# A change to a kernel

A Trainium2 kernel in raw Bass for eight cores. Each change is traced through the code before it is run; then its result is given, and at the end why.

## The inputs

From the reference program:

~~~python
kernel_name = 'mk_seq_preln_d1_jaxref_1024_0ae864'
def setup_inputs(seed: int = 0):
    np.random.seed(seed)
    _w = jnp.asarray
    def _L0_attn_setup():
        import jax, jax.numpy as jnp
        import numpy as np
        D_MODEL = 1024
        SCALE = float(np.sqrt(D_MODEL))
        key = jax.random.key(seed)
        k1, k2, k3 = jax.random.split(key, 3)
        input_data = jax.random.normal(k1, (4, 2048, D_MODEL), dtype=jnp.float32)
        qk = jax.random.normal(k2, (D_MODEL, D_MODEL), dtype=jnp.float32) / SCALE
        ov = jax.random.normal(k3, (D_MODEL, D_MODEL), dtype=jnp.float32) / SCALE
        return {'input_data': input_data, 'qk': qk, 'ov': ov}
    _L0_attn_in = _L0_attn_setup()
    def _L0_ffn_setup():
        import jax, jax.numpy as jnp
        import numpy as np
        from jax import lax
        DIM = 1024
        N_EXPERTS = 16
        TOPK = 4
        N_GROUPS = 4
        TOPK_GROUPS = 2
        ROUTE_SCALE = 1.0
        INTER = 512
        SHARED_INTER = 2 * INTER
        def _gate(x, gate_w):
            T = x.shape[0]
            logits = x @ gate_w.T
            scores = jax.nn.softmax(logits.astype(jnp.float32), axis=-1)
            original_scores = scores
            g = scores.reshape(T, N_GROUPS, N_EXPERTS // N_GROUPS)
            group_scores = g.max(axis=-1)
            _, gidx = lax.top_k(group_scores, TOPK_GROUPS)
            gmask = jnp.zeros_like(group_scores).at[jnp.arange(T)[:, None], gidx].set(1.0)
            masked = (g * gmask[..., None]).reshape(T, N_EXPERTS)
            _, indices = lax.top_k(masked, TOPK)
            weights = jnp.take_along_axis(original_scores, indices, axis=1)
            weights = weights * ROUTE_SCALE
            return (weights.astype(x.dtype), indices)
        key = jax.random.key(seed)
        ks = jax.random.split(key, 8)
        s = lambda fan_in: 1.0 / np.sqrt(fan_in)
        return {'x': jax.random.normal(ks[0], (2, 1024, DIM), dtype=jnp.float32), 'gate_w': jax.random.normal(ks[1], (N_EXPERTS, DIM), dtype=jnp.float32) * s(DIM), 'w1': jax.random.normal(ks[2], (N_EXPERTS, DIM, INTER), dtype=jnp.float32) * s(DIM), 'w2': jax.random.normal(ks[3], (N_EXPERTS, INTER, DIM), dtype=jnp.float32) * s(INTER), 'w3': jax.random.normal(ks[4], (N_EXPERTS, DIM, INTER), dtype=jnp.float32) * s(DIM), 'ws1': jax.random.normal(ks[5], (DIM, SHARED_INTER), dtype=jnp.float32) * s(DIM), 'ws2': jax.random.normal(ks[6], (SHARED_INTER, DIM), dtype=jnp.float32) * s(SHARED_INTER), 'ws3': jax.random.normal(ks[7], (DIM, SHARED_INTER), dtype=jnp.float32) * s(DIM)}
    _L0_ffn_in = _L0_ffn_setup()
    _d = {
        "L0_attn_input_data": _L0_attn_in["input_data"],
        "L0_attn_qk": _L0_attn_in["qk"],
        "L0_attn_ov": _L0_attn_in["ov"],
        "L0_ffn_gate_w": _L0_ffn_in["gate_w"],
        "L0_ffn_w1": _L0_ffn_in["w1"],
        "L0_ffn_w2": _L0_ffn_in["w2"],
        "L0_ffn_w3": _L0_ffn_in["w3"],
        "L0_ffn_ws1": _L0_ffn_in["ws1"],
        "L0_ffn_ws2": _L0_ffn_in["ws2"],
        "L0_ffn_ws3": _L0_ffn_in["ws3"],
    }
    _x0 = _d["L0_attn_input_data"]
    _d["L0_attn_input_data"] = jax.random.normal(jax.random.fold_in(jax.random.key(seed), 1), (2, 8192, 1024), dtype=_x0.dtype)
    del _x0
    return _d
~~~

## The kernel

This version passes the check below. Parts that the changes do not touch are left out, as marked.

~~~python
import contextlib
import numpy as np
import concourse.bass as bass
import concourse.mybir as mybir
from concourse.bass_utils import run_bass_kernel_spmd
F32 = mybir.dt.float32
BF16 = mybir.dt.bfloat16
I32 = mybir.dt.int32
U32 = mybir.dt.uint32
AF = mybir.ActivationFunctionType
ALU = mybir.AluOpType
AX = mybir.AxisListType
D = 1024
SEQ = 8192
NSLOT = 16
NT = NSLOT * 128
NPANEL = 8
PKT = 8
# ... lines 19 to 24 left out
NTH = NT // TCH
GT = 16 * NSLOT
TOPK = 4
NTILE = (TOPK * NT + NEXP * 127) // 128
NROW = NTILE * 128
NW = NEXP * 128
WCOL = 12288
# ... lines 32 to 38 stand in the diff
    return STREAM[i % NSTR] + i // NSTR
TAB = {}
# ... lines 41 to 45 left out
JOBS = []
for _p in range(NPANEL):
    for _m in range(2 * _p, NSLOT):
        JOBS.append((_p, _m))
FIRST = [next(j for j, (p, m) in enumerate(JOBS) if p == q) for q in range(NPANEL)] + [len(JOBS)]
NUNIT = NSLOT + NPANEL * PKT
NQ = 32
NCONV = NEXP * WCOL // CVW
UNITS = [("own", k) for k in range(4)]
for _k in range(4):
    UNITS += [("own", 4 + _k), ("key", 2 * _k), ("key", 2 * _k + 1)]
NFRONT = len(UNITS)
UNITS += [("own", _k) for _k in range(8, NSLOT)] + [("key", _k) for _k in range(PKT, NPANEL * PKT)]
# ... lines 59 to 64 left out
TURNS = [n for n in range(NUNIT) if ON_PE[n]]
TURN_DMA = [n for n in range(NUNIT) if not ON_PE[n]]
def finish_at(m):
    return FIRST[m // 2] + m % 2 if m >= 2 else 14 + m
def attention_order():
# ... lines 70 to 93 left out
    def after(j):
        for m in range(NSLOT):
            d = j - finish_at(m)
            if d == 3:
                order.append(("fnorm", m))
            elif d == 4:
                order.append(("ftp", m))
            elif d == 5:
                order.append(("fov", m))
# ... lines 103 to 106 left out
    for j in range(len(JOBS)):
        order.append(("qk", j))
# ... lines 109 to 112 left out
        if j >= 2:
            order.append(("pv", j - 2))
        if 1 <= j < 9:
            order += [("q", 15 + 2 * j), ("qe", 15 + 2 * j)]
        while nu < NUNIT and UNIT_JOB[nu] <= j:
            order.append(("unit", nu))
# ... lines 119 to 124 left out
    j = len(JOBS)
    order += [("ll", j - 1), ("pt", j - 1), ("pv", j - 2)]
    after(j)
    order.append(("pv", j - 1))
# ... lines 129 to 141 stand in the diff
BANK = [use for use in ORDER if use[0] in ("tp", "ftp") or (use[0] == "q" and use[1] >= 16)]
BANK = [use for use in BANK if use[0] != "tp" or use[1] >= NFRONT]
STGB = [n % 5 if n < NFRONT else n % 3 for n in range(NUNIT)]
STGN = [STGB[:n + 1].count(STGB[n]) for n in range(NUNIT)]
STGP = [max([q for q in range(n) if STGB[q] == STGB[n]], default=-1) for n in range(NUNIT)]
QENG = ["A" if g < 16 or g % 2 == 0 else "V" for g in range(NQ)]
QA = [QENG[:g].count("A") for g in range(NQ + 1)]
QV = [QENG[:g].count("V") for g in range(NQ + 1)]
VBUF = [0, 1, 0, 1, 2, 0, 1, 2]
SUSERS = [(what, k) for what, k in ORDER if what in ("qk", "fov")]
SUIX = {use: i for i, use in enumerate(SUSERS)}
class Once:
# ... lines 154 to 156 left out
    def wait_ge(self, sem, value):
        if value > self.got.get(sem.name, 0):
            self.eng.wait_ge(sem, value)
            self.got[sem.name] = value
def _bcast(ap, inner):
    return bass.AP(ap.tensor, ap.offset, [list(ap.ap[0]), list(ap.ap[1]), [0, inner]])
def b3(a, inner):
    return a.rearrange("p (a b) -> p a b", b=inner)
def build_program():
    nc = bass.Bass("TRN2", target_bir_lowering=False)
    x_seq = nc.dram_tensor("x_seq", [SEQ, D], F32, kind="ExternalInput").ap()
    x_own = nc.dram_tensor("x_own", [NSLOT, 128, D], F32, kind="ExternalInput").ap()
# ... lines 169 to 180 left out
    with contextlib.ExitStack() as stk:
        def sem(name):
            return stk.enter_context(nc.semaphore(name))
# ... lines 184 to 195 left out
        STG2 = sb("STG2", [128, D], F32, attn)
        XOWNF = sb("XOWNF", [128, D], F32, attn)
        FT = sb("FT", [128, D], BF16, attn)
        MASKBB = sb("MASKBB", [128, 512], BF16, attn)
        def acc(m):
            return ACC[:, m * D:(m + 1) * D]
        def smc(c, n=1):
            return SM[:, c:c + n]
        def stg(n):
# ... lines 205 to 212 left out
        def lncell(n, k, count=1):
            at = [32, 40, 96, 104][n % 4] + k
            return SM[:, at:at + 1] if count == 1 else SM[:, at:at + 9:8]
        Q = sb("Q", [128, 8 * NT], BF16, attn)
# ... lines 217 to 225 left out
        PS_S = [ps("PS_SE", [128, 1024], F32, pan), ps("PS_SO", [128, 1024], F32, pan)]
# ... lines 227 to 232 left out
        consts_set, cv_done = sem("consts_set"), sem("cv_done")
        idb_in, mask_in, ovb_in = sem("idb_in"), sem("mask_in"), sem("ovb_in")
        qkb_in = [sem(f"qkb_in{i}") for i in range(4)]
        o_tp, o_ev = sem("o_tp"), sem("o_ev")
        s13_in, s2_in = [sem("s13_in0"), sem("s13_in1")], [sem("s2_in0"), sem("s2_in1")]
        x_ld = [sem(f"x_ld{i}") for i in range(5)]
        u_stat, u_scale, u_norm = sem("u_stat"), sem("u_scale"), sem("u_norm")
        xt_in = [sem(f"xt_in{i}") for i in range(8)]
        q_mm, q_evv, q_eva = sem("q_mm"), sem("q_evv"), sem("q_eva")
# ... lines 242 to 248 stand in the diff
        def kslice(buf, dch, lo, n):
            return KP[buf][:, dch * 1024 + lo: dch * 1024 + lo + n]
        def vslice(p, kt, lo, n):
# ... lines 252 to 257 stand in the diff
                return ROWS[:, (k % 4) * D:(k % 4 + 1) * D]
            return vslice(k // PKT, k % PKT, 0, 1024)
        def unit_cols(n):
            kind, k = UNITS[n]
            if kind == "own":
                at = ((k // 4) % 2) * 4096
                return b3(XLNT[:, at: at + 4096], 512)[:, :, (k % 4) * 128:(k % 4 + 1) * 128]
            kt = k % PKT
            return b3(KP[(k // PKT) % 2][:, :], 1024)[:, :, kt * 128:(kt + 1) * 128]
        def turn_out(n):
            return PSPT if n < NFRONT and n % 2 else PSTP
        def rows_free(w, k):
# ... lines 270 to 275 stand in the diff
        def q_taken(w, g):
# ... lines 277 to 280 left out
        def width(j):
            p, m = JOBS[j]
# ... lines 283 to 285 left out
        def last_job(m):
            return FIRST[m // 2] + m % 2
# ... lines 288 to 293 left out
        def bank_free(w, use):
# ... lines 295 to 298 left out
            elif what == "q":
# ... lines 300 to 302 left out
        def cols_free(w, n):
            kind, k = UNITS[n]
            if kind == "own":
                if k >= 8:
                    w.wait_ge(q_mm, 8 * (k // 4 - 1))
            elif k >= 2 * PKT:
                w.wait_ge(qk_done, FIRST[k // PKT - 1])
        def s_free(w, k):
            if k >= 2:
# ... lines 312 to 314 left out
                else:
                    w.wait_ge(f_add, n + 1)
        def att_sync(s):
            w = Once(s)
            def transpose(n):
                w.wait_ge(u_norm, n + 1)
# ... lines 321 to 325 left out
            for what, n in LOADS:
# ... lines 327 to 335 stand in the diff
                    src = x_own[k] if kind == "own" else x_seq[k * 128:(k + 1) * 128, :]
                    s.dma_start(stg(n), src).then_inc(x_ld[STGB[n]], 16)
        def att_gpsimd(g):
# ... lines 339 to 344 left out
            for q in range(4):
                cols = slice(q * 2048, (q + 1) * 2048)
                w.wait_ge(u_norm, 2 * q)
# ... lines 348 to 350 left out
            for what, k in ORDER:
# ... lines 352 to 354 left out
                elif what == "qk":
                    due += CONV_RATE[JOBS[k][0]] if k >= 2 else 0.0
                    while c < min(NCONV, int(due)):
                        w.wait_ge(qk_done, k + 1)
                        convert(g, c)
                        c += 1
                    if k == len(JOBS) - 4:
                        w.wait_ge(pv_done, FIRST[6])
                        g.dma_start(WS[0][:, 0:8192], w_img[NEXP][:, 0:8192]).then_inc(s13_in[0], 16)
                    elif k == len(JOBS) - 1:
                        w.wait_ge(u_norm, NUNIT)
                        g.dma_start(WS[0][:, 8192:WCOL], w_img[NEXP][:, 8192:WCOL]).then_inc(s2_in[0], 16)
                        w.wait_ge(qk_done, FIRST[7])
                        g.dma_start(WS[1][:, 0:8192], w_img[NEXP + 1][:, 0:8192]).then_inc(s13_in[1], 16)
        def convert(g, c):
            n, lo = c // 6, (c % 6) * CVW
            src = w_img[n][:, lo: lo + CVW]
            rows = slice(n * 128, (n + 1) * 128)
            dst = wb13[rows, lo: lo + CVW] if lo < 8192 else wb2[rows, lo - 8192: lo - 8192 + CVW]
            g.dma_start(dst, src).then_inc(cv_done, 16)
        def att_vector(v):
            w = Once(v)
            w.wait_ge(consts_set, 4)
            def unit(u):
                w.wait_ge(x_ld[STGB[u]], 16 * STGN[u])
                w.wait_ge(u_norm, u - 3)
                w.wait_ge(u_stat, 4 * u)
                v.bn_stats(BST[:, 0:6], stg(u)[:, 0:512]).then_inc(u_stat, 1)
                v.bn_stats(BST[:, 6:12], stg(u)[:, 512:1024]).then_inc(u_stat, 1)
                w.wait_ge(u_stat, 4 * u + 2)
                at = [32, 40, 96, 104][u % 4]
                v.bn_aggr(SM[:, at:at + 2], BST[:, :]).then_inc(u_stat, 1)
                w.wait_ge(u_stat, 4 * u + 3)
                v.tensor_scalar(lncell(u, NMEAN), lncell(u, MEAN), -1.0, None, ALU.mult).then_inc(u_stat, 1)
            def tp(n):
                w.wait_ge(o_tp, TURNS.index(n) + 1)
                cols_free(w, n)
                v.tensor_copy(unit_cols(n), b3(turn_out(n)[:, :], 128)).then_inc(o_ev, 1)
            def softmax(j):
                p, m = JOBS[j]
                par, ext = j % 2, width(j)
                S = PS_S[SUIX[("qk", j)] % 2]
                w.wait_ge(qk_done, j + 1)
                w.wait_ge(nm_done, j - 1)
                v.reduce_max(smc(C_NRM + par), S[:, 0:ext], axis=AX.X, negate=True).then_inc(mx_done, 1)
# ... lines 400 to 411 left out
            def ll(j):
                p, m = JOBS[j]
# ... lines 414 to 421 left out
            def pv(j):
                p, m = JOBS[j]
                w.wait_ge(pv_done, j + 1)
                if p == 0:
                    if m >= 10:
                        w.wait_ge(q_mm, NQ)
                    v.tensor_copy(acc(m), PS_PV[:, :]).then_inc(ac_done, 1)
                else:
                    w.wait_ge(ac_done, FIRST[p])
                    v.scalar_tensor_tensor(acc(m), acc(m), smc(C_ALPHA + j % 3), PS_PV[:, :],
                                           ALU.mult, ALU.add).then_inc(ac_done, 1)
            def fnorm(m):
                w.wait_ge(ll_done, last_job(m) + 1)
                w.wait_ge(f_norm, m - 1)
# ... lines 436 to 444 stand in the diff
                v.bn_stats(FST[:, 0:6], acc(m)[:, 0:512]).then_inc(f_bn, 1)
                v.bn_stats(FST[:, 6:12], acc(m)[:, 512:1024]).then_inc(f_bn, 1)
                w.wait_ge(f_bn, 3 * m + 2)
                v.bn_aggr(MV[:, 2 * m: 2 * m + 2], FST[:, :]).then_inc(f_bn, 1)
            for what, k in ORDER:
                if what == "unit":
                    unit(k)
                elif what == "te":
                    tp(k)
                elif what == "qe":
# ... lines 455 to 458 left out
                elif what == "qk":
                    softmax(k)
                elif what == "ll":
                    ll(k)
                elif what == "pv":
                    pv(k)
                elif what == "fnorm":
                    fnorm(k)
                elif what == "fov":
                    fov(k)
        def att_scalar(s):
            w = Once(s)
            w.wait_ge(consts_set, 4)
            def scales(u, count, before):
                w.wait_ge(u_stat, 4 * (u + count))
                s.activation(lncell(u, LNV, count), lncell(u, VAR, count), AF.Ln,
                             bias=CONST[:, 2:3]).then_inc(u_scale, 1)
                w.wait_ge(u_scale, before + 1)
                s.activation(lncell(u, RSTD, count), lncell(u, LNV, count), AF.Exp,
# ... lines 478 to 483 left out
            def norm(u):
# ... lines 485 to 489 left out
                elif k >= 4:
                    w.wait_ge(o_tp, UIX[("own", k - 4)] + 1)
                s.activation(unit_row(u), stg(u), AF.Identity, scale=lncell(u, RSTD),
                             bias=lncell(u, NMR)).then_inc(u_norm, 1)
# ... lines 494 to 505 left out
            def softmax(j):
                p, m = JOBS[j]
                par, ext = j % 2, width(j)
                S = PS_S[SUIX[("qk", j)] % 2]
# ... lines 510 to 525 left out
            def fnorm(m):
                w.wait_ge(ac_done, last_job(m) + 1)
                w.wait_ge(f_rl, m + 1)
                w.wait_ge(f_tp, m)
                w.wait_ge(u_norm, NFRONT)
                s.activation(FB[:, :], acc(m), AF.Identity, scale=smc(C_RL + m % 2)).then_inc(f_norm, 1)
            def ftp(m):
                w.wait_ge(f_tp, m + 1)
                w.wait_ge(f_mm, m)
                s.copy(FT[:, :], PSTP[:, :]).then_inc(f_tev, 1)
# ... lines 536 to 554 left out
        def att_tensor(t):
            w = Once(t)
            w.wait_ge(idb_in, 16)
            def tp(n):
                w.wait_ge(u_norm, n + 1)
# ... lines 560 to 567 left out
            def qproj(g):
# ... lines 569 to 576 left out
                for dch in range(8):
                    at = (sg % 2) * 4096 + dch * 512
# ... lines 579 to 581 left out
            def qk(j):
                p, m = JOBS[j]
                k = SUIX[("qk", j)]
                S = PS_S[k % 2]
# ... lines 586 to 599 left out
                ins.then_inc(qk_done, 1)
# ... lines 601 to 621 left out
            def ftp(m):
                w.wait_ge(f_norm, m + 1)
# ... lines 624 to 628 left out
            def fov(m):
# ... lines 630 to 639 left out
                ins.then_inc(f_mm, 1)
            for what, k in ORDER:
# ... lines 642 to 647 left out
                elif what == "pt":
                    pt(k)
                elif what == "pv":
                    pv(k)
                elif what == "ftp":
                    ftp(k)
                elif what == "fov":
# ... lines 655 to 665 left out
        XF = sb("XF", [128, 8 * NT], BF16)
# ... lines 667 to 670 left out
        XLO = sb("XLO", [128, 2048], BF16)
# ... lines 672 to 675 left out
        LOG = sb("LOG", [128, GT], F32)
        EXPS = sb("EXPS", [128, GT], F32)
        GSC = sb("GSC", [128, GT], F32)
        POSI = sb("POSI", [128, TOPK * NSLOT], I32)
# ... lines 680 to 686 stand in the diff
        WIXF, EI, TRIF = SCR[:, 0:2 * NTILE], SCR[:, 1280:1280 + NTILE], SCR[:, D + 128:D + 256]
        XRL = WB1[:, 6 * D:12 * D]
        HOTB, HOTJ, TOKV = WB1[:, 0:2048], WB1[:, 2048:2048 + 16 * NTILE], WB1[:, 3328:3328 + 32 * NTILE]
        GWF, POSF = SCR[:, D:D + 128], SCR[:, D:D + TOPK * NSLOT]
# ... lines 691 to 703 left out
        LOP = ps("LOP", [128, 1024], BF16, low)
# ... lines 705 to 715 left out
        NX = NTILE + NSH
        def tab(name):
            at, n = TAB[name]
# ... lines 719 to 723 left out
        def xfs(dch, m):
            at = (m // 4) * 4096 + dch * 512 + (m % 4) * 128
# ... lines 726 to 728 left out
        def xlo(lane):
            return XLO[:, lane * D:(lane + 1) * D]
# ... lines 731 to 738 left out
        def four(buf, m, n):
            return buf[:, (m % 4) * n:(m % 4) * n + n]
# ... lines 741 to 751 left out
        gw_in, tab_in = sem("gw_in"), sem("tab_in")
        gw_split, t_const = sem("gw_split"), sem("t_const")
        t_ln, t_norm, t_split = sem("t_ln"), sem("t_norm"), sem("t_split")
        t_hi, t_hiev, t_lo, t_loev = sem("t_hi"), sem("t_hiev"), sem("t_lo"), sem("t_loev")
        g_mm, g_log = sem("g_mm"), sem("g_log")
        r_step, r_log, r_exp, r_sel = sem("r_step"), sem("r_log"), sem("r_exp"), sem("r_sel")
        r_rank, r_pos, r_wix = sem("r_rank"), sem("r_pos"), sem("r_wix")
        xn_out, sh_out = [sem(f"xn_out{i}") for i in range(6)], sem("sh_out")
        hot_b, hot_j, tokv, sort_mm, tok_set = sem("hot_b"), sem("hot_j"), sem("tokv"), sem("sort_mm"), sem("tok_set")
        s_h1, s_h3, s_silu, s_mul = sem("s_h1"), sem("s_h3"), sem("s_silu"), sem("s_mul")
        s_y, z_ev = sem("s_y"), sem("z_ev")
        x_in = [sem(f"x_in{i}") for i in range(4)]
        w13_in = [sem(f"w13_in{i}") for i in range(4)]
        w2_in = [sem(f"w2_in{i}") for i in range(4)]
        x_tp, x_ev, h1_mm, h3_mm = sem("x_tp"), sem("x_ev"), sem("h1_mm"), sem("h3_mm")
        h_silu, h_mul, a_tp, a_ev = sem("h_silu"), sem("h_mul"), sem("a_tp"), sem("a_ev")
        y_mm, y_ev0, y_ev1 = sem("y_mm"), sem("y_ev0"), sem("y_ev1")
        xs_ev, as_ev, as_mm, z_mm = sem("xs_ev"), sem("as_ev"), sem("as_mm"), sem("z_mm")
        y_out = [sem(f"y_out{i}") for i in range(4)]
# ... lines 771 to 777 stand in the diff
            s.dma_start(TRIF, tabs[:, NTAB - 128:NTAB]).then_inc(tab_in, 16)
            for m in range(NSLOT):
# ... lines 780 to 792 left out
            for m in range(NSLOT):
                s.wait_ge(c_add, TOPK * m + TOPK)
                s.wait_ge(z_ev, 2 * m + 2)
                s.dma_start(out_d[m], acc(m)).then_inc(o_out[m % 4], 16)
            for q in range(4):
                s.wait_ge(o_out[q], 16 * NSLOT // 4)
        def ffn_gpsimd(g):
            w = Once(g)
            last = g.to_reg(NW - 1)
            g.memset(ONES[:, :], 1.0).then_inc(t_const, 1)
            w.wait_ge(tab_in, 32)
            g.dma_start(WBS[1][:, 8192:WCOL], w_img[NEXP + 1][:, 8192:WCOL]).then_inc(s2_in[1], 16)
            def rows(i):
                if i == 0:
                    w.wait_ge(tok_set, 1)
                    for q in range(6):
                        w.wait_ge(xn_out[q], 16 * ((NSLOT - q + 5) // 6))
                if i >= 4:
                    w.wait_ge(x_tp, i - 3)
                    w.wait_ge(x_in[i % 4], 16 * (i // 4))
                if i >= NTILE:
                    m = NFS + i - NTILE
                    g.dma_start(xin(i), xn_d[m * 128:(m + 1) * 128, :]).then_inc(x_in[i % 4], 16)
                    return
                j = tile_of(i)
                g.indirect_dma_start(xin(i), None, xn_d,
                                     bass.IndirectOffsetOnAxis(ap=TOK[:, j:j + 1], axis=0)).then_inc(x_in[i % 4], 16)
            def weights(i, name):
# ... lines 821 to 824 left out
                if i == 0:
                    w.wait_ge(s_h3, NHB)
# ... lines 827 to 829 left out
                elif i < 4:
                    w.wait_ge(s_h3, NHB) if name == "w13" else w.wait_ge(s_y, 2 * NFS)
# ... lines 832 to 845 left out
                ix = bass.IndirectOffsetOnAxis(ap=WIX[:, j:j + 1], axis=0)
# ... lines 847 to 855 left out
            for i in range(4):
                rows(i)
# ... lines 858 to 862 left out
            for i in range(NTILE):
                rows(i + 4)
# ... lines 865 to 868 left out
            rows(NTILE + 4)
            for q in range(4):
                w.wait_ge(y_out[q], 16 * ((NTILE - q + 3) // 4))
# ... lines 872 to 879 stand in the diff
                                     bass.IndirectOffsetOnAxis(ap=POSI[:, k * NSLOT + m:k * NSLOT + m + 1], axis=0)).then_inc(g_in[n % NG], 16)
        def ffn_vector(v):
# ... lines 882 to 884 left out
            v.tensor_copy(GW[:, 0:128], GWF).then_inc(gw_split, 1)
            w.wait_ge(gw_split, 1)
            v.tensor_sub(GW[:, 128:256], GWF, GW[:, 0:128]).then_inc(gw_split, 1)
# ... lines 888 to 890 left out
            v.tensor_copy(TRIB[:, :], TRIF).then_inc(t_const, 1)
            def split(m):
# ... lines 893 to 896 left out
                v.tensor_copy(xrow(m), scr(lane)).then_inc(t_split, 1)
# ... lines 898 to 903 stand in the diff
                              YP[:, (m % 2) * 512:(m % 2) * 512 + 16]).then_inc(g_log, 1)
            def mul(k):
                w.wait_ge(s_silu, k + 1)
                w.wait_ge(s_h3, k + 1)
                w.wait_ge(s_y, 8 * (k // 8 - 1))
                v.tensor_mul(APR[k // 8][:, (k % 8) * 512:(k % 8 + 1) * 512], sil(k),
                             H3[k % 2][:, :]).then_inc(s_mul, 1)
            c_done = 0
            def zadd(tt):
                for h in range(2):
                    if tt < NFS:
                        w.wait_ge(s_y, 2 * tt + h + 1)
                    else:
                        w.wait_ge(z_mm, 2 * (tt - NFS) + h + 1)
                    v.tensor_add(acc(tt)[:, h * 512:(h + 1) * 512], acc(tt)[:, h * 512:(h + 1) * 512],
                                 YP[:, h * 512:(h + 1) * 512]).then_inc(z_ev, 1)
            split(0)
# ... lines 921 to 930 stand in the diff
                nonlocal n
                i.then_inc(r_step, 1)
                n += 1
                w.wait_ge(r_step, n)
            rmax, rsum = ROWM[:, 0:NSLOT], ROWM[:, NSLOT:2 * NSLOT]
            w.wait_ge(g_log, NSLOT)
            step(v.reduce_max(rmax, b3(LOG[:, :], 16), axis=AX.X, negate=True))
            v.tensor_tensor(b3(LOG[:, :], 16), b3(LOG[:, :], 16), _bcast(rmax, 16), ALU.add).then_inc(r_log, 1)
            w.wait_ge(r_exp, 1)
            step(v.reduce_sum(rsum, b3(EXPS[:, :], 16), axis=AX.X))
# ... lines 941 to 947 stand in the diff
            wa4, wc4 = (spread(x, (16, NSLOT), (4, 4), (1, 4)) for x in (WA, WC))
# ... lines 949 to 951 left out
            step(v.tensor_tensor(WA, WA, WC, ALU.add))
# ... lines 953 to 978 stand in the diff
            step(v.reduce_sum(TE, b3(WA, 16), axis=AX.X))
# ... lines 980 to 986 stand in the diff
            step(v.reduce_sum(EI, b3(PROD[:, 0:16 * NTILE], 16), axis=AX.X))
# ... lines 988 to 991 left out
            step(i)
# ... lines 993 to 1000 stand in the diff
            step(v.tensor_tensor(b3(PROD[:, 0:TOPK * GT], GT), b3(ONEHOT[:, :], GT),
                                 spread(WC, (0, TOPK), (1, GT)), ALU.mult))
            step(v.reduce_sum(POSF, b3(PROD[:, 0:TOPK * GT], 16), axis=AX.X))
# ... lines 1004 to 1006 left out
            step(v.tensor_copy(JTF, JT))
# ... lines 1008 to 1015 stand in the diff
                v.tensor_tensor(b3(four(HOTB, m, 512), 128), spread(tab("i128"), (0, TOPK), (1, 128)),
                                spread(PMF[:, m:m + 1], (NSLOT, TOPK), (0, 128)), ALU.is_equal).then_inc(hot_b, 1)
                v.tensor_tensor(b3(four(HOTJ, m, 4 * NTILE), NTILE), spread(tab("i128"), (0, TOPK), (1, NTILE)),
                                spread(JTF[:, m:m + 1], (NSLOT, TOPK), (0, NTILE)), ALU.is_equal).then_inc(hot_j, 1)
# ... lines 1020 to 1027 stand in the diff
            v.tensor_copy(TOK[:, :], TOKF).then_inc(tok_set, 1)
            w.wait_ge(r_pos, 1)
# ... lines 1030 to 1037 stand in the diff
                v.tensor_copy(two(XT, i, 1024), XTP[:, :]).then_inc(x_ev, 1)
            def combine(upto):
                nonlocal c_done
                while c_done < min(upto, TOPK * NSLOT):
                    n = c_done
                    m, k = n // TOPK, n % TOPK
                    w.wait_ge(g_in[n % NG], 16 * (n // NG + 1))
                    w.wait_ge(z_ev, 2 * NFS if m < NFS else 2 * m + 2)
                    w.wait_ge(c_add, n)
                    v.scalar_tensor_tensor(acc(m), gbuf(n), CK[:, k * NSLOT + m:k * NSLOT + m + 1], acc(m),
                                           ALU.mult, ALU.add).then_inc(c_add, 1)
                    c_done += 1
            xev(0)
            for i in range(NIT + 1):
# ... lines 1052 to 1064 left out
                    w.wait_ge(y_out[(i - 1) % 4], 16 * ((i - 1) // 4))
                    v.tensor_copy(ys(i - 1)[:, 0:512], YP[:, 0:512]).then_inc(y_ev0, 1)
# ... lines 1067 to 1073 stand in the diff
            rstd = smc(C_RSTD, NSLOT)
            nmr = smc(C_NMR, NSLOT)
            s.activation(rstd, MV[:, 1:2 * NSLOT:2], AF.Ln, bias=CONST[:, 2:3]).then_inc(t_ln, 1)
            w.wait_ge(t_ln, 1)
            s.activation(rstd, rstd, AF.Exp, scale=CONST[:, 1:2]).then_inc(t_ln, 1)
            w.wait_ge(t_ln, 3)
# ... lines 1080 to 1087 stand in the diff
                at = (m // 4) * 4096
# ... lines 1089 to 1096 stand in the diff
                s.activation(sil(k), H1[k % 2][:, :], AF.Silu).then_inc(s_silu, 1)
            norm(0)
            for m in range(NSLOT):
# ... lines 1100 to 1107 stand in the diff
                w.wait_ge(hot_j, m + 1)
                w.wait_ge(sort_mm, m - 3)
                w.wait_ge(tab_in, 32)
# ... lines 1111 to 1117 stand in the diff
            def x_evict(q):
                w.wait_ge(x_tp, q + 1)
                w.wait_ge(h3_mm, last_item(q - 2) + 1)
                s.copy(two(XT, q, 1024), XTP[:, :]).then_inc(xs_ev, 1)
            for i in range(NIT + 1):
                if i > NTILE:
# ... lines 1124 to 1128 left out
                    s.copy(two(AT, i - 1, 512), ATP[:, :]).then_inc(as_ev, 1)
                if i < NIT:
                    w.wait_ge(h1_mm, i + 1)
                    w.wait_ge(h_mul, i - 1)
                    w.wait_ge(s_mul, NHB)
                    s.activation(sil(i), H1[i % 2][:, :], AF.Silu).then_inc(h_silu, 1)
                if 1 <= i <= NTILE:
                    w.wait_ge(y_mm, 2 * (i - 1) + 2)
                    w.wait_ge(y_out[(i - 1) % 4], 16 * ((i - 1) // 4))
                    s.copy(ys(i - 1)[:, 512:1024], YP[:, 512:1024]).then_inc(y_ev1, 1)
                if i + 1 < NIT and i + 1 >= NTILE and (i + 1 - NTILE) % 2 == 0:
                    x_evict(x_of(i + 1))
        def ffn_tensor(t):
            w = Once(t)
            w.wait_ge(gw_split, 2)
            def tp(m):
# ... lines 1145 to 1152 left out
                w.wait_ge(t_loev, m)
# ... lines 1154 to 1156 left out
                i.then_inc(t_lo, 1)
            def logits(m):
                lane = m % 2
                w.wait_ge(t_hiev, m + 1)
                w.wait_ge(t_loev, m + 1)
# ... lines 1162 to 1171 left out
            def shared_up(k):
                g, b = k // 8, k % 8
                half, ich = b // 4, b % 4
                w.wait_ge(s13_in[half], 16)
                w.wait_ge(t_hiev, 4 * g + 4)
                w.wait_ge(s_silu, k - 1)
                w.wait_ge(s_mul, k - 1)
                for ps_h, mm, off in ((H1[k % 2], s_h1, 0), (H3[k % 2], s_h3, 4096)):
                    for dch in range(8):
                        lo = off + dch * 512 + ich * 128
                        at = g * 4096 + dch * 512
                        i = t.matmul(ps_h[:, :], WBS[half][:, lo: lo + 128], XF[:, at: at + 512],
                                     start=(dch == 0), stop=(dch == 7))
                    i.then_inc(mm, 1)
            def shared_down(tt):
                g, q = tt // 4, tt % 4
                w.wait_ge(g_log, NSLOT)
                w.wait_ge(s_mul, 8 * g + 8)
                w.wait_ge(s2_in[0], 16)
                w.wait_ge(s2_in[1], 16)
                for h in range(2):
                    w.wait_ge(z_ev, 2 * (tt - 1) + h + 1)
                    for b in range(8):
                        lo = 8192 + (b % 4) * 1024 + h * 512
                        at = b * 512 + q * 128
                        i = t.matmul(YP[:, h * 512:(h + 1) * 512], APR[g][:, at: at + 128],
                                     WBS[b // 4][:, lo: lo + 512], start=(b == 0), stop=(b == 7))
                    i.then_inc(s_y, 1)
            def ranks():
                w.wait_ge(r_sel, 1)
                w.wait_ge(t_const, 2)
                w.wait_ge(t_loev, NSLOT)
                t.matmul(RANK[:, 0:GT], TRIB[:, :], SELB[:, :], start=True, stop=False)
                for m in range(NSLOT - 1):
                    t.matmul(RANK[:, (m + 1) * 16:GT], ONES[:, :],
                             spread(SELB[:, m * 16:m * 16 + 1], (0, NSLOT - 1 - m), (1, 16)),
                             start=False, stop=(m == NSLOT - 2))
                for m in range(NSLOT):
                    i = t.matmul(RANK[:, GT:GT + 16], ONES[:, :], SELB[:, m * 16:(m + 1) * 16],
                                 start=(m == 0), stop=(m == NSLOT - 1))
                i.then_inc(r_rank, 1)
            for m in range(NSLOT):
# ... lines 1214 to 1221 stand in the diff
                w.wait_ge(tokv, 2 * m + 2)
                for k in range(TOPK):
                    i = t.matmul(SORT, four(HOTB, m, 512)[:, k * 128:(k + 1) * 128],
# ... lines 1225 to 1241 stand in the diff
                w.wait_ge(xs_ev, i - NTILE)
                for dch in range(8):
# ... lines 1244 to 1255 left out
            def up(i):
# ... lines 1257 to 1260 left out
                w.wait_ge(s_silu, NHB)
                w.wait_ge(s_mul, NHB)
# ... lines 1263 to 1270 left out
            def z_down(i):
# ... lines 1272 to 1275 left out
                for h in range(2):
                    if half == 0:
                        w.wait_ge(y_ev1 if h else y_ev0, NTILE)
                        w.wait_ge(z_ev, 2 * (NFS + s - 1) + h + 1)
# ... lines 1280 to 1288 left out
            def down(i):
                w.wait_ge(a_ev, i + 1)
                w.wait_ge(w2_in[i % 4], 16 * (i // 4 + 1))
                w.wait_ge(z_ev, 2 * NFS)
# ... lines 1293 to 1327 left out
def kernel(L0_attn_input_data, L0_attn_qk, L0_attn_ov, L0_ffn_gate_w,
# ... lines 1329 to 1349 left out
    def put(name, rows):
        at, n = TAB[name]
# ... lines 1352 to 1378 left out
~~~

## The check

Each version is built for the chip and then run in the instruction-level simulator with its race detector on. The run must end, and the outputs must be finite and agree with the reference within bounds. A version can fail by a data race, a semaphore race, a deadlock, NaN or inf, wrong values, a read of memory that it has not written, or a refusal by the build. The simulator fills memory that was never written with NaN and refuses most reads of bytes that still belong to an earlier tile.

## Change 1, to the kernel above

~~~diff
--- before.py
+++ after.py
@@ -32,7 +32,7 @@
 CVW = 2048
 FAR = 65536.0
 NSTR = 4
-NFS = 8
+NFS = 0
 NSH = NSLOT - NFS
 STREAM = [sum((NTILE - q + NSTR - 1) // NSTR for q in range(r)) for r in range(NSTR)]
 def tile_of(i):
@@ -129,13 +129,18 @@
     for d in range(1, 6):
         after(j + d)
     return order
+OWN_IN = ["x", "q0", "x", "q0", "x", "q0", "x", "x", "x", "q8", "x", "q8", "q10", "x", "q8", "stg"]
+OWN_TURN = [OWN_IN[:m + 1].count(OWN_IN[m]) for m in range(NSLOT)]
+OWN_PREV = [max([q for q in range(m) if OWN_IN[q] == OWN_IN[m]], default=-1) for m in range(NSLOT)]
 def load_order():
     events = [((UNIT_JOB[n - 3] + 0.6 if n >= NFRONT + 3 else -2, 0, n), "load") for n in range(NUNIT)]
     for n in TURN_DMA:
         kind, k = UNITS[n]
         free = FIRST[k // PKT - 1] if kind == "key" and k >= 2 * PKT else 0
         events.append(((max(UNIT_JOB[n] + 0.5, free), 1, n), "turn"))
-    events += [((finish_at(m) + 4.2, 2, m), "own") for m in range(NSLOT)]
+    for m in range(NSLOT):
+        free = finish_at(OWN_PREV[m]) + 5.3 if OWN_PREV[m] >= 0 else 0
+        events.append(((max(free, min(finish_at(m) + 1.2, len(JOBS) - 3.5 + 0.5 * (m - 13))), 2, m), "own"))
     return [(what, at[2]) for at, what in sorted(events)]
 ORDER = attention_order()
 LOADS = load_order()
@@ -242,7 +247,8 @@
         qk_done, mx_done, nm_step, nm_done = sem("qk_done"), sem("mx_done"), sem("nm_step"), sem("nm_done")
         al_done, ex_done, ll_done = sem("al_done"), sem("ex_done"), sem("ll_done")
         pt_done, pt_ev, pv_done, ac_done = sem("pt_done"), sem("pt_ev"), sem("pv_done"), sem("ac_done")
-        f_in, f_rl, f_norm, f_mm, f_add = sem("f_in"), sem("f_rl"), sem("f_norm"), sem("f_mm"), sem("f_add")
+        f_rl, f_norm, f_mm, f_add = sem("f_rl"), sem("f_norm"), sem("f_mm"), sem("f_add")
+        f_in = {buf: sem(f"f_in_{buf}") for buf in ("x", "q0", "q8", "q10", "stg")}
         f_bn, f_tp, f_tev = sem("f_bn"), sem("f_tp"), sem("f_tev")
         def qsl(dch, lo, n):
             return Q[:, dch * NT + lo: dch * NT + lo + n]
@@ -252,6 +258,13 @@
             if VBUF[p] == 2:
                 return Q[:, kt * NT + lo: kt * NT + lo + n]
             return VP[VBUF[p]][:, kt * 1024 + lo: kt * 1024 + lo + n]
+        def own_row(m):
+            if OWN_IN[m] == "x":
+                return b3(XOWNF[:, :], 128)
+            if OWN_IN[m] == "stg":
+                return b3(STG2[:, :], 128)
+            at = int(OWN_IN[m][1:]) * 64
+            return b3(Q[:, :].bitcast(F32), NT // 2)[:, :, at:at + 128]
         def unit_row(n):
             kind, k = UNITS[n]
             if kind == "own":
@@ -270,6 +283,7 @@
             p = k // PKT
             if VBUF[p] == 2 and p < 6:
                 w.wait_ge(qk_done, FIRST[3] + 2)
+                w.wait_ge(f_add, 6)
             elif p >= 2:
                 last = max(q for q in range(p) if VBUF[q] == VBUF[p])
                 w.wait_ge(pv_done, FIRST[last + 1])
@@ -327,9 +341,17 @@
                 if what == "turn":
                     transpose(n)
                 elif what == "own":
-                    w.wait_ge(f_add, n)
                     w.wait_ge(u_norm, NFRONT)
-                    s.dma_start(XOWNF[:, :], x_own[n]).then_inc(f_in, 16)
+                    w.wait_ge(f_add, OWN_PREV[n] + 1)
+                    if OWN_IN[n] == "q0":
+                        w.wait_ge(qk_done, last_job(1) + 1)
+                    elif OWN_IN[n] == "q8":
+                        w.wait_ge(qk_done, last_job(9) + 1)
+                    elif OWN_IN[n] == "q10":
+                        w.wait_ge(qk_done, last_job(11) + 1)
+                    elif OWN_IN[n] == "stg":
+                        w.wait_ge(u_norm, NUNIT)
+                    s.dma_start(own_row(n), b3(x_own[n], 128)).then_inc(f_in[OWN_IN[n]], 16)
                 else:
                     kind, k = UNITS[n]
                     w.wait_ge(u_norm, STGP[n] + 1)
@@ -436,9 +458,9 @@
                 v.reciprocal(smc(C_RL + m % 2), smc(C_LL + m)).then_inc(f_rl, 1)
             def fov(m):
                 S = PS_S[SUIX[("fov", m)] % 2]
-                w.wait_ge(f_in, 16 * (m + 1))
+                w.wait_ge(f_in[OWN_IN[m]], 16 * OWN_TURN[m])
                 w.wait_ge(f_mm, m + 1)
-                v.tensor_add(acc(m), XOWNF[:, :], S[:, :]).then_inc(f_add, 1)
+                v.tensor_add(b3(acc(m), 128), own_row(m), b3(S[:, :], 128)).then_inc(f_add, 1)
                 w.wait_ge(f_add, m + 1)
                 w.wait_ge(f_bn, 3 * m)
                 w.wait_ge(u_stat, 4 * NUNIT if m >= 14 else 0)
@@ -680,7 +702,7 @@
         TOK = sb("TOK", [128, NTILE], I32)
         CK = sb("CK", [128, TOPK * NSLOT], F32)
         WIX = sb("WIX", [128, NTILE], I32)
-        MS, SELF, ONEHOT, SELB = LOG, EXPS, XLO[:, 0:TOPK * GT], XLO[:, 1024:1024 + GT]
+        MS, SELF2, ONEHOT, SELB = LOG, EXPS[:, :].bitcast(BF16), XLO[:, 0:TOPK * GT], XLO[:, 1024:1024 + GT]
         SMALL = XLO[:, 1280:2048].bitcast(F32)
         GMAX, GSEL = SMALL[:, 0:64], SMALL[:, 64:128]
         ROWM, EXPT = SMALL[:, 128:160], SMALL[:, 160:224]
@@ -771,7 +793,6 @@
         g_in, c_add = [sem(f"g_in{i}") for i in range(NG)], sem("c_add")
         o_out = [sem(f"o_out{i}") for i in range(4)]
         NHB = 2 * NFS
-        EARLY = 4
         def ffn_sync(s):
             s.dma_start(GWF, gwt_img).then_inc(gw_in, 16)
             s.dma_start(TABS[:, :], tabs[:, 0:NTAB - 128]).then_inc(tab_in, 16)
@@ -872,8 +893,8 @@
             w.wait_ge(y_mm, 2 * NTILE)
             for n in range(TOPK * NSLOT):
                 m, k = n // TOPK, n % TOPK
-                if n in (6, 12, 18):
-                    rows(NTILE + 5 + (n - 6) // 6)
+                if n >= 18 and (n - 18) % 4 == 0 and NTILE + 5 + (n - 18) // 4 < NX:
+                    rows(NTILE + 5 + (n - 18) // 4)
                 w.wait_ge(c_add, n - NG + 1)
                 w.wait_ge(g_in[n % NG], 16 * (n // NG))
                 g.indirect_dma_start(gbuf(n), None, ys_d,
@@ -898,6 +919,9 @@
                 w.wait_ge(t_split, 2 * m + 1)
                 w.wait_ge(g_mm, m - 1)
                 v.tensor_sub(xlo(lane), scr(lane), xrow(m)).then_inc(t_split, 1)
+            def lo_evict(m):
+                w.wait_ge(t_lo, m + 1)
+                v.tensor_copy(xlo(m % 2), LOP[:, :]).then_inc(t_loev, 1)
             def take_logits(m):
                 w.wait_ge(g_mm, m + 1)
                 v.tensor_copy(LOG[:, m * 16:(m + 1) * 16],
@@ -921,10 +945,9 @@
             for m in range(NSLOT):
                 if m + 1 < NSLOT:
                     split(m + 1)
+                lo_evict(m)
                 if m >= 1:
                     take_logits(m - 1)
-                if m >= NSLOT - EARLY:
-                    mul(m - (NSLOT - EARLY))
             take_logits(NSLOT - 1)
             n = 0
             def step(i):
@@ -941,7 +964,6 @@
             step(v.reciprocal(rsum, rsum))
             step(v.tensor_tensor(b3(GSC[:, :], 16), b3(EXPS[:, :], 16), _bcast(rsum, 16), ALU.mult))
             step(v.reduce_max(GMAX[:, :], b3(GSC[:, :], 4), axis=AX.X))
-            mul(4)
             mine = spread(GMAX[:, 0:1], (4, NSLOT), (1, 4), (0, 4))
             other = spread(GMAX[:, 0:1], (4, NSLOT), (0, 4), (1, 4))
             before = spread(tab("lt4"), (0, NSLOT), (4, 4), (1, 4))
@@ -953,26 +975,21 @@
             step(v.reduce_sum(GSEL[:, :], b3(WA, 4), axis=AX.X))
             step(v.tensor_scalar(GSEL[:, :], GSEL[:, :], 2.0, None, ALU.is_lt))
             step(v.tensor_tensor(b3(MS[:, :], 4), b3(GSC[:, :], 4), _bcast(GSEL[:, :], 4), ALU.mult))
-            mul(5)
             for m in range(NSLOT):
                 i = v.max(TOP8[:, m * 8:(m + 1) * 8], MS[:, m * 16:(m + 1) * 16])
             step(i)
-            mul(6)
             for m in range(NSLOT):
                 i = v.max_index(IDX8[:, m * 8:(m + 1) * 8], TOP8[:, m * 8:(m + 1) * 8],
                                 MS[:, m * 16:(m + 1) * 16])
             step(i)
             step(v.tensor_copy(IDXF, IDX8))
-            mul(7)
             for k in range(TOPK):
                 i = v.tensor_tensor(b3(ONEHOT[:, k * GT:(k + 1) * GT], 16),
                                     spread(tab("i128"), (0, NSLOT), (1, 16)),
                                     spread(IDXF[:, k:k + 1], (8, NSLOT), (0, 16)), ALU.is_equal)
             step(i)
-            mul(8)
-            step(v.reduce_sum(SELF[:, :], ONEHOT[:, :].rearrange("p (k x) -> p x k", k=TOPK), axis=AX.X))
-            v.tensor_copy(SELB[:, :], SELF[:, :]).then_inc(r_sel, 1)
-            mul(9)
+            step(v.tensor_add(SELF2, ONEHOT[:, 0:2 * GT], ONEHOT[:, 2 * GT:4 * GT]))
+            v.tensor_add(SELB[:, :], SELF2[:, 0:GT], SELF2[:, GT:2 * GT]).then_inc(r_sel, 1)
             w.wait_ge(r_rank, 1)
             step(v.tensor_copy(TOT, RANK[:, GT:GT + 16]))
             step(v.tensor_tensor(b3(WA, 16), _bcast(TOT, 16), spread(tab("j16"), (0, 16), (1, 16)), ALU.is_gt))
@@ -980,7 +997,6 @@
             step(v.tensor_tensor(b3(WA, 16), b3(tab("lt16"), 16), spread(TE, (0, 16), (1, 16)), ALU.mult))
             step(v.reduce_sum(START, b3(WA, 16), axis=AX.X))
             step(v.tensor_tensor(END, START, TE, ALU.add))
-            mul(10)
             wrow, wsame = WIXF[:, 0:NTILE], WIXF[:, NTILE:2 * NTILE]
             step(v.tensor_tensor(b3(PROD[:, 0:16 * NTILE], 16), spread(END, (0, NTILE), (1, 16)),
                                  spread(tab("i128"), (1, NTILE), (0, 16)), ALU.is_le))
@@ -993,8 +1009,6 @@
             step(v.scalar_tensor_tensor(wrow[:, 1:NTILE], wsame[:, 1:NTILE], FAR, wrow[:, 1:NTILE],
                                         ALU.mult, ALU.add))
             v.tensor_copy(WIX[:, :], wrow).then_inc(r_wix, 1)
-            mul(11)
-            mul(12)
             w.wait_ge(r_wix, 1)
             step(v.scalar_tensor_tensor(b3(WC, 16), spread(START, (0, NSLOT), (1, 16)), 128.0,
                                         b3(RANK[:, 0:GT], 16), ALU.mult, ALU.add))
@@ -1008,8 +1022,6 @@
             step(v.tensor_copy(PMF, PM))
             step(v.scalar_tensor_tensor(POSF, PMF, float(NTILE), JTF, ALU.mult, ALU.add))
             v.tensor_copy(POSI[:, :], POSF).then_inc(r_pos, 1)
-            for k in range(13, NHB):
-                mul(k)
             def hot(m):
                 w.wait_ge(sort_mm, m - 3)
                 w.wait_ge(tokv, 2 * (m - 3))
@@ -1020,8 +1032,6 @@
             w.wait_ge(r_step, n)
             for m in range(NSLOT):
                 hot(m)
-                if m % 4 == 3:
-                    zadd(m // 4)
             w.wait_ge(sort_mm, NSLOT)
             step(v.tensor_scalar(TOKF, SORT[:, NTILE:2 * NTILE], 128.0, None, ALU.mult))
             step(v.tensor_tensor(TOKF, TOKF, SORT[:, 0:NTILE], ALU.add))
@@ -1030,8 +1040,6 @@
             step(v.tensor_tensor(b3(PROD[:, 0:TOPK * GT], GT), b3(ONEHOT[:, :], GT),
                                  spread(GSC[:, 0:1], (0, TOPK), (1, GT)), ALU.mult))
             step(v.reduce_sum(CK[:, :], b3(PROD[:, 0:TOPK * GT], 16), axis=AX.X))
-            for tt in range(4, NFS):
-                zadd(tt)
             def xev(i):
                 w.wait_ge(x_tp, i + 1)
                 w.wait_ge(h3_mm, i - 1)
@@ -1067,7 +1075,7 @@
                 elif i > NTILE and (i - NTILE) % 2 == 0:
                     zadd(NFS + (i - NTILE) // 2 - 1)
                 if i >= NTILE + 5:
-                    combine(3 * (i - NTILE - 4))
+                    combine(min(3 * (i - NTILE - 4), TOPK * (NFS + (i - NTILE) // 2)))
             combine(TOPK * NSLOT)
         def ffn_scalar(s):
             w = Once(s)
@@ -1080,8 +1088,9 @@
             def norm(m):
                 lane = m % 2
                 w.wait_ge(t_split, 2 * (m - 1))
-                w.wait_ge(gw_split, 2)
-                w.wait_ge(t_const, 2)
+                if m >= 1:
+                    w.wait_ge(gw_split, 2)
+                    w.wait_ge(t_const, 2)
                 s.activation(scr(lane), acc(m), AF.Identity, scale=rstd[:, m:m + 1],
                              bias=nmr[:, m:m + 1]).then_inc(t_norm, 1)
             def evac(m):
@@ -1089,8 +1098,6 @@
                 w.wait_ge(t_hi, m + 1)
                 s.copy(b3(XF[:, at:at + 4096], 512)[:, :, (m % 4) * 128:(m % 4 + 1) * 128],
                        b3(XTP[:, :], 128)).then_inc(t_hiev, 1)
-                w.wait_ge(t_lo, m + 1)
-                s.copy(xlo(m % 2), LOP[:, :]).then_inc(t_loev, 1)
             def silu(k):
                 w.wait_ge(s_h1, k + 1)
                 w.wait_ge(s_mul, k - 1)
@@ -1100,8 +1107,6 @@
                 if m + 1 < NSLOT:
                     norm(m + 1)
                 evac(m)
-                if m >= NSLOT - EARLY:
-                    silu(m - (NSLOT - EARLY))
             w.wait_ge(r_log, 1)
             s.activation(EXPS[:, :], LOG[:, :], AF.Exp).then_inc(r_exp, 1)
             def token_values(m):
@@ -1111,7 +1116,7 @@
                 src, dst = four(HOTJ, m, 4 * NTILE), b3(four(TOKV, m, 8 * NTILE), 2 * NTILE)
                 s.activation(dst[:, :, 0:NTILE], b3(src, NTILE), AF.Identity, scale=tab("p")).then_inc(tokv, 1)
                 s.activation(dst[:, :, NTILE:2 * NTILE], b3(src, NTILE), AF.Identity, scale=float(m)).then_inc(tokv, 1)
-            for k in range(EARLY, NHB):
+            for k in range(NHB):
                 silu(k)
             for m in range(NSLOT):
                 token_values(m)
@@ -1214,8 +1219,6 @@
                 tp(m)
                 if m >= 1:
                     logits(m - 1)
-                if m >= NSLOT - EARLY:
-                    shared_up(m - (NSLOT - EARLY))
             logits(NSLOT - 1)
             def sort(m):
                 w.wait_ge(hot_b, m + 1)
@@ -1225,17 +1228,9 @@
                                  four(TOKV, m, 8 * NTILE)[:, k * 2 * NTILE:(k + 1) * 2 * NTILE],
                                  start=(m == 0 and k == 0), stop=(m == NSLOT - 1 and k == TOPK - 1))
                 i.then_inc(sort_mm, 1)
-            for k in range(EARLY, 10):
-                shared_up(k)
             ranks()
-            for k in range(10, NHB):
-                shared_up(k)
             for m in range(NSLOT):
-                if m % 4 == 0:
-                    shared_down(m // 4)
                 sort(m)
-            for tt in range(4, NFS):
-                shared_down(tt)
             def tp_x(i):
                 w.wait_ge(x_in[i % 4], 16 * (i // 4 + 1))
                 w.wait_ge(x_ev, min(i, NTILE))
~~~

### Trace

1. The hunks, in order.
 - `NFS = 0`, so `NSH = 16`, `NX = NTILE+16` and `NHB = 0`.
 - `OWN_IN`, `OWN_TURN`, `OWN_PREV` and new "own" times in `load_order`.
 - `f_in` becomes five semaphores. `own_row(m)` picks XOWNF, STG2 or an F32 view of Q.
 - `rows_free` gains `f_add` 6. `att_sync` loads by buffer, and `fov` adds in 3-D.
 - `SELF2` is EXPS as bf16. `EARLY` goes.
 - gpsimd issues `rows` at n = 18, 22, and so on.
 - `lo_evict` moves LOP's copy from ScalarE to VectorE.
 - Every `mul`, early `zadd`, `shared_up` and `shared_down` call goes. The reduce becomes two adds. `combine` gets a bound.
 - `norm(0)` skips two waits.

2. Own loads in Q. `at = int(...)*64` gives 0, 512 and 640 F32 columns with a row of `NT // 2` = 1024 per dch. "q0" is therefore bf16 columns 0..255 of each dch (slots 0 and 1), "q8" is 1024..1279 (slots 8 and 9) and "q10" is 1280..1535 (slots 10 and 11). Could a later qk still read those columns? "q0" waits `qk_done` for `last_job(1)+1` = 2, and jobs 0 and 1 are the only ones of slots 0 and 1. "q8" waits for `last_job(9)+1`, and "q10" for `last_job(11)+1`. Each is its slots' last panel, so the readers are finished.

3. Does V in Q meet an own row? `vslice` for `VBUF` 2 uses columns 0..1023 of each kt block, which covers "q0" but not "q8" or "q10". "q0" serves m = 1, 3, 5. The added `w.wait_ge(f_add, 6)` holds panel 4's rows until m = 5 is added. `finish_at(5)` = FIRST[2]+1 = 31, so its fov falls near job 36, before FIRST[3]+2 = 44. The wait is reachable and closes the overlap.

4. Counts of `f_in`. For "x" the m values are 0, 2, 4, 6, 7, 8, 10, 13 and the turns 1..8. Load m = 2 waits `f_add` 1, and m = 13 waits `f_add` 11. One load per buffer is in flight, and `16 * OWN_TURN[m]` fits. "stg" (m = 15) waits `u_norm` NUNIT, so STG2's last normalisation has read it. The Trainium skill's DMA page warns that two DMAs in flight on one semaphore can satisfy a wait early; the buffer waits keep that from arising here.

5. `lo_evict`. Vector runs `split(m+1)`, `lo_evict(m)`, `take_logits(m-1)`. At m = 0, `split(1)` waits `g_mm` 0 and then `t_lo` 1 comes from PE's tp(0). At m = 5, `split(6)` waits `g_mm` 5, that is logits(4), which needs `t_loev` 5, given in trip 4. At m = 15 only `lo_evict(15)` and `take_logits(14)` run, then `take_logits(15)`. No cycle appears. xlo's lane is overwritten after `t_lo`, when PE has read it, and LOP's next transpose waits `t_loev`.

6. Selection. `SELF2` is 512 bf16 values in EXPS's 1024 bytes. EXPS's last reader, the GSC multiply, was closed by `step`. ONEHOT is XLO 0..1023 and SELB 1024..1279, so they are disjoint. The sums are 0 or 1, exact in bf16. `norm(0)` writes lane 0 while GWF and TRIF start at column D, in the other lane; norm(1) keeps both waits.

7. `combine` and `rows`. With d = i-NTILE, `zadd` has covered d//2 tiles by iteration d. The bound 4*(d//2) therefore stays inside tiles whose `z_ev` is set: d = 8 gives min(12, 16) = 12, d = 20 gives 40, and the last, d = 32, gives 64. `rows` at n = 18..58 issue NTILE+5..NTILE+15, which is all of them. Could gpsimd starve PE? rows(NTILE+5) comes after the n = 17 wait, `c_add` ≥ 18-NG. Vector reaches 12 at d = 8 and 15 at d = 9, before the tile is consumed at d = 10. NG and PE's prefetch order are unprinted, so no deadlock is established.

8. The removed shared blocks and their waits. `shared_up` held `w.wait_ge(s13_in[half], 16)`, and `shared_down` held both `s2_in` waits. No printed line now calls either function, so no printed wait reaches those four semaphores. The DMAs still run: `WS[0][:, 0:8192]`, `WS[0][:, 8192:WCOL]` and `WS[1][:, 0:8192]` at the end of attention, and `WBS[1][:, 8192:WCOL]` at the head of `ffn_gpsimd`.

9. Who writes those bytes next? `weights(i, name)` has `w.wait_ge(s_h3, NHB)` for i = 0. For `i < 4` it has `w.wait_ge(s_h3, NHB) if name == "w13" else w.wait_ge(s_y, 2*NFS)`. This guards the w13 half by the shared up-reads and the w2 half by the shared down-reads, the same 0..8191 and 8192.. split as WBS. It shows that early expert weights are loaded over the shared weights. The allocation lines are left out; the guard's form is the evidence.

10. With the old numbers, `s_h3` ≥ 16 followed PE's `s13_in` waits and `s_y` ≥ 16 followed both `s2_in` waits, so the first loads had landed before the overwrite. Now `wait_ge(s_h3, 0)` and `wait_ge(s_y, 0)` emit nothing, since `Once` skips a value not above 0. Does another chain stand in? `tok_set`, `xn_out` and `sort_mm` carry routing and rows, none carries completion of the s13 or s2 loads. Does the common gpsimd queue order the writes? The Trainium skill's DMA page says that DMAs on one queue or engine are not ordered in their writes, and that only the completion semaphore is. The two writes are unordered, although the first will usually have landed long before.

11. Later users. `z_down` with s = 0 waits non-positive `z_ev` values, and `down`'s wait of 0 is harmless because the row gather already follows `tok_set`. Shared items from NTILE on take weights through the unchanged stream.

12. Weighing. The attention buffers, LOP's move and the selection close on printed lines. The outstanding fault is write against write on the shared weight slots, whose ordering went with the `s13_in` and `s2_in` waits. Values would most likely be right, so a race report should come first. The doubt rests on the left-out slot addresses and the left-out lines of `weights`. The forecast is a data race.

Verdict before the run: it fails with a data race (chance of passing: 36 in 100).

### Result

The version passed the check. It also gave the right result on a Trainium2 chip.

## Why change 1 passed

A near version deadlocked:

~~~text
DeadlockException: Deadlock detected!
simulate(): machine quiescent with 5 timeline(s) still parked — deadlock:
  Core 0: PE is stuck at I-17271 (EventSemaphore, just before kernel.py:1239): x_in2 (Sem197) is 368 and must be >= 384. Everything found on this core that adds to it has run; PL I-9002 (DMACopy, kernel.py:836) is the last in program order.
  Core 0: ACT is stuck at I-11761 (EventSemaphore, just before kernel.py:1126): x_tp (Sem207) is 94 and must be >= 95. PE I-17279 (Matmult, kernel.py:1239) would add 1, but comes 8 instructions after I-17271, where PE is stuck.
[cut]
~~~

From that version to this one:

~~~diff
--- before.py
+++ after.py
@@ -894,6 +894,6 @@
             for n in range(TOPK * NSLOT):
                 m, k = n // TOPK, n % TOPK
-                if n >= 18 and n % 5 == 3 and NTILE + 5 + (n - 18) // 5 < NX:
-                    rows(NTILE + 5 + (n - 18) // 5)
+                if n >= 18 and (n - 18) % 4 == 0 and NTILE + 5 + (n - 18) // 4 < NX:
+                    rows(NTILE + 5 + (n - 18) // 4)
                 w.wait_ge(c_add, n - NG + 1)
                 w.wait_ge(g_in[n % NG], 16 * (n // NG))
~~~

The near version broke at the supply of the last shared rows. Here `NTILE` = (4·2048 + 16·127)//128 = 79 and `NSH` = 16, so rows 79 to 94 must all be issued. The opening loops and `rows(NTILE + 4)` reach 83, which leaves 84 to 94, eleven rows, for the gather loop of 64 trips.

`if n >= 18 and (n - 18) % 4 == 0 and NTILE + 5 + (n - 18) // 4 < NX` fires at n = 18, 22, … 58: eleven rows, the last being 94.

The near version's `n % 5 == 3` fires at 18, 23, … 63: ten rows, ending at 93. Row 94 would have needed n = 68. PE's wait for row 94 is on `x_in[94 % 4]`, that is x_in2, for 16·(94//4 + 1) = 384. Row 90 had left it at 368, as the message says. PE's transpose of row 94 would have made `x_tp` 95, so ACT's `w.wait_ge(x_tp, q + 1)` in `x_evict(94)` parks too.

The rule comes from the code and the message: every wait needs an increment that is actually issued. `combine`'s bound of `TOPK * (NFS + (i - NTILE) // 2)` also keeps each combined tile behind its `zadd`. The run passed in the simulator and on the chip.

The trace in hindsight. Step 10 went wrong, and the forecast of step 12 rests on it. From the vanished `w.wait_ge(s13_in[half], 16)` and the `s2_in` waits it concluded that the first expert loads overwrite the shared weight slots unordered. Step 9 had taken the guard `w.wait_ge(s_h3, NHB) if name == "w13" else w.wait_ge(s_y, 2 * NFS)` as proof of the address, and step 10 took the lack of another printed chain as proof of missing order, though the printed lines show neither the destination of `weights` nor every wait before it. That showed a suspicion, not a race. The run reported none; which line or fact closes it is not established, and the skill page's warning that one DMA queue does not order writes still holds.

Step 7 visited the deciding place and counted it rightly: "`rows` at n = 18..58 issue NTILE+5..NTILE+15, which is all of them". With `NTILE` = 79 worked out and row 94's `x_in` target of 384 written down, that count settles the risk that the near version met. Recounts of steps 2 to 6 agree with the code.

To carry over. When a change spreads issues over a fixed loop by a modulus, count the trips that fire against the items that must be issued, and check the last item's semaphore target. A removed wait can be called a data race between two DMA writes only where the lines also show the same destination and no other order.
